# A change to a kernel

A Trainium2 kernel in raw Bass for eight cores. Each change is traced through the code before it is run; then its result is given, and at the end why.

## The inputs

From the reference program:

~~~python
kernel_name = 'mk_prb_d1_jaxref_1024_c22093'
def setup_inputs(seed: int = 0):
    np.random.seed(seed)
    _w = jnp.asarray
    def _L0_attn_setup():
        import jax, jax.numpy as jnp
        import numpy as np
        BSZ, T, DM, N = (8, 4096, 1024, 64)
        LN_EPS = 1e-05
        key = jax.random.key(seed)
        ks = jax.random.split(key, 7)
        return {'x': jax.random.normal(ks[0], (BSZ, T, DM), jnp.float32), 'log_A': jax.random.normal(ks[1], (DM, N), jnp.float32) * 0.01 - 4.0, 'B_param': jax.random.normal(ks[2], (DM, N), jnp.float32) * 0.01, 'C_param': jax.random.normal(ks[3], (DM, N), jnp.float32) * 0.01, 'D_param': jnp.ones((DM,), jnp.float32), 'log_dt': jax.random.normal(ks[4], (DM,), jnp.float32) * 0.01 - 4.0, 'ln_gamma': jnp.ones((DM,), jnp.float32), 'ln_beta': jnp.zeros((DM,), jnp.float32), 'W_out': jax.random.normal(ks[5], (DM, DM), jnp.float32) / np.sqrt(DM).astype(np.float32), 'b_out': jnp.zeros((DM,), jnp.float32)}
    _L0_attn_in = _L0_attn_setup()
    def _L0_ffn_setup():
        import jax, jax.numpy as jnp
        import numpy as np
        EMB = 1024
        FF = 4 * EMB
        def _ternary(w):
            scale = jnp.maximum(jnp.mean(jnp.abs(w)), 1e-08)
            w_t = jnp.clip(jnp.round(w / scale), -1.0, 1.0)
            return w + jax.lax.stop_gradient(w_t - w)
        key = jax.random.key(seed)
        kx, k1, k2, kb1, kb2 = jax.random.split(key, 5)
        x = jax.random.normal(kx, (4, 2048, EMB), dtype=jnp.float32)
        lim1 = 1.0 / np.sqrt(EMB)
        lim2 = 1.0 / np.sqrt(FF)
        W1 = jax.random.uniform(k1, (FF, EMB), jnp.float32, -lim1, lim1)
        b1 = jax.random.uniform(kb1, (FF,), jnp.float32, -lim1, lim1)
        W2 = jax.random.uniform(k2, (EMB, FF), jnp.float32, -lim2, lim2)
        b2 = jax.random.uniform(kb2, (EMB,), jnp.float32, -lim2, lim2)
        return {'x': x, 'W1': W1, 'b1': b1, 'W2': W2, 'b2': b2}
    _L0_ffn_in = _L0_ffn_setup()
    _d = {
        "L0_attn_x": _L0_attn_in["x"],
        "L0_attn_log_A": _L0_attn_in["log_A"],
        "L0_attn_B_param": _L0_attn_in["B_param"],
        "L0_attn_C_param": _L0_attn_in["C_param"],
        "L0_attn_D_param": _L0_attn_in["D_param"],
        "L0_attn_log_dt": _L0_attn_in["log_dt"],
        "L0_attn_ln_gamma": _L0_attn_in["ln_gamma"],
        "L0_attn_ln_beta": _L0_attn_in["ln_beta"],
        "L0_attn_W_out": _L0_attn_in["W_out"],
        "L0_attn_b_out": _L0_attn_in["b_out"],
        "L0_ffn_W1": _L0_ffn_in["W1"],
        "L0_ffn_b1": _L0_ffn_in["b1"],
        "L0_ffn_W2": _L0_ffn_in["W2"],
        "L0_ffn_b2": _L0_ffn_in["b2"],
    }
    _x0 = _d["L0_attn_x"]
    _d["L0_attn_x"] = jax.random.normal(jax.random.fold_in(jax.random.key(seed), 1), (8, 2048, 1024), dtype=_x0.dtype)
    del _x0
    return _d
~~~

## The kernel

This version passes the check below. Parts that the changes do not touch are left out, as marked.

~~~python
import math
import numpy as np
from contextlib import ExitStack
import concourse.bass as bass
import concourse.mybir as mybir
from concourse.bass_utils import run_bass_kernel_spmd
F32 = mybir.dt.float32
BF16 = mybir.dt.bfloat16
FP8 = mybir.dt.float8e4
U8 = mybir.dt.uint8
U32 = mybir.dt.uint32
AF = mybir.ActivationFunctionType
ALU = mybir.AluOpType
AX = mybir.AxisListType
T, D, NS, L, M, FF = 2048, 1024, 64, 128, 16, 4096
NU = 4
KX = 5
NKX = KX + 1
PAIRS = [(k, j) for k in range(NKX) for j in range(k + 1)]
NR = len(PAIRS)
NV = NR + NKX + 1
RW = 64
LAM0 = math.exp(-8.0)
TSn = 2048.0
EPS = 1e-5
NB, BT, NF, NP = 4, 512, 32, 16
ONE8, MINUS8 = 56.0, 184.0
NRES = 7
W1_ORDER = [7, 8, 9, 0, 10, 11, 1, 12, 13, 2, 14, 3, 4, 15, 5, 6]
W1_RANK = {p: i for i, p in enumerate(W1_ORDER)}
STREAM_SLOT = {7: 2, 8: 1, 9: 0, 10: 2, 11: 1, 12: 0, 13: 1, 14: 0, 15: 0}
STREAM_PREV = {10: 7, 11: 8, 12: 9, 13: 11, 14: 12, 15: 14}
STREAM_USE = {p: sum(1 for q in STREAM_SLOT if q < p and STREAM_SLOT[q] == STREAM_SLOT[p])
              for p in STREAM_SLOT}
NMR = 2 * NKX
CW = 256 + (NKX + 1) * NMR
RWID = 3 * 512 + 3 * 128
K_ORDER = [0, 1, NU] + list(range(2, NU))
BC_ORDER = [NU] + list(range(NU))
CUTS = [slice(0, 512), slice(512, 1024)]
LAST_CUTS = [slice(0, 512), slice(512, 768), slice(768, 1024)]
W2_ORDER = list(range(3, NP)) + [0, 1, 2]
def _host_constants():
# ... lines 44 to 62 left out
    rr = np.arange(T, dtype=np.float64)
    for k in range(NKX):
        cWE[NR + k, :] = np.cumsum(np.exp(-LAM0 * rr) * (rr / TSn) ** k / math.factorial(k))
    cWE[NR + NKX, :] = 1.0
    c["cQ"] = cQ.astype(np.float32)
    c["cWE"] = cWE.astype(np.float32)
    cC = np.zeros((128, CW))
    for hf in range(2):
        cC[64 * hf:64 * hf + 64, hf * 128:(hf + 1) * 128] = 1.0
        for k in range(NKX):
            cC[64 * hf:64 * hf + 64, 256 + k * NMR + 2 * k + hf] = 1.0
    cC[0:NMR, 256 + NKX * NMR:] = np.eye(NMR)
    c["cC"] = cC.astype(np.float32)
    c["cID"] = np.eye(128, dtype=np.float32)
    return c
def build_nc():
    nc = bass.Bass("TRN2", target_bir_lowering=False)
    def din(name, shape):
        return nc.dram_tensor(name, shape, F32, kind="ExternalInput")
    x_in = din("x", [T, D])
    abc_in = din("abc", [128, 3 * 512])
    rows_in = din("rows", [2, RWID])
    par_in = din("par", [128, NF + 24])
    wo_in = din("wo", [4, 128, 2048])
    bout = din("bout", [D])
    w1_in = din("w1", [NP, 128, 2048])
    w2_in = din("w2", [NP, 128, 2048])
    b2 = din("b2", [D])
    cP_in = din("cP", [128, (NU + 1) * 128])
    cQ_in = din("cQ", [128, M * NR])
    cWE_in = din("cWE", [NV, M * 128])
    cC_in = din("cC", [128, CW])
    cID_in = din("cID", [128, 128])
    out_t = nc.dram_tensor("out", [T, D], F32, kind="ExternalOutput")
    scr_yw = nc.dram_tensor("scr_yw", [T, D], F32)
    scr_t = nc.dram_tensor("scr_t", [128, 1], F32)
    cur = [16512]
    def place(size):
        at = cur[0]
        cur[0] = at + (size + 31) // 32 * 32
        assert cur[0] <= 229344, cur[0]
        return at
    def at(name, cols, dt, offset):
        return nc.alloc_sbuf_tensor_at(name, [128, cols], dt, offset=offset)
    a_W1Q = place(32768)
    a_W2Q = place(32768)
# ... lines 109 to 140 left out
    S = at("S", 8 * NR, F32, a_H1 + 30720)
# ... lines 142 to 144 left out
    yws = [at(f"yws{i}", D, F32, a_H2 + 16384 + 4096 * i) for i in range(2)]
    PF = at("PF", (NU + 1) * 128, F32, a_H2 + 28672)
    wv = [at("wv0", M * 128, BF16, a_H2 + 24576), at("wv1", M * 128, BF16, a_R)]
    PP = [at(f"PP{i}", (NU + 1) * 128, BF16, a_R + 4096 + 1280 * i) for i in range(2)]
# ... lines 149 to 151 left out
    lB, lC = lBC[:, 0:512], lBC[:, 512:1024]
    dte = at("dte", 512, F32, a_W2Q + 6144)
    lG = at("lG", 512, F32, a_W2Q + 8192)
    mrow = at("mrow", 512, F32, a_W2Q + 10240)
    rD = at("rD", 512, BF16, a_XT + 4096)
    selb = at("selb", 256, BF16, a_XT + 5120)
    wk = [at(f"wk{k}", 512, F32, a_W2Q + 12288 + 2048 * k) for k in range(NKX)]
    wg = [at(f"wg{k}", 512, F32, a_W2Q + 24576 + 2048 * k) for k in range(NU)]
    gh = at("gh", 512, F32, a_XT + 2048)
    rows = at("rows", RWID, F32, a_XT + 6144)
    cC = at("cCs", CW, F32, a_XT + 14336)
    xr = [at(f"xr{i}", D, F32, a_XT + 8192 * i) for i in range(2)]
    yr = [at(f"yr{i}", D, F32, a_XT + 4096 + 8192 * i) for i in range(2)]
    bo_bc = at("bo_bc", D, F32, a_XT + 16384)
# ... lines 166 to 171 left out
    def small(name, cols, dt=F32):
        return at(name, cols, dt, place(cols * (2 if dt == BF16 else 4)))
# ... lines 174 to 194 left out
    nc.const_aps.register(F32, 0.0, cst[:, 0:1])
    nc.const_aps.register(F32, 1.0, cst[:, 1:2])
    pX = nc.alloc_psum_tensor("pX", [128, 1024], F32)
    pQ = nc.alloc_psum_tensor("pQ", [128, 1024], F32)
    pY = nc.alloc_psum_tensor("pY", [128, 1024], F32)
    pW = nc.alloc_psum_tensor("pW", [128, 1024], F32)
    ptile = [pX, pQ, pY, pW]
    pA = [t_[:, hf * 512:(hf + 1) * 512] for t_ in ptile for hf in range(2)]
    xbank = [pX[:, 0:512].bitcast(BF16), pX[:, 512:1024].bitcast(BF16)]
    vbank = pQ[:, 512:1024].bitcast(BF16)
    st = ExitStack()
    def sem(name):
        return st.enter_context(nc.semaphore(name))
    def out_psum(e, n, cs):
        return ptile[0][:, 0:256] if n == 2 else ptile[e % 4][:, cs]
    def bc_row(t, off, n=128, width=D):
        return bass.AP(t, off, [[0, n], [1, width]])
    with st:
        d_rows = sem("d_rows")
        d_cC = sem("d_cC")
        d_lA = sem("d_lA")
# ... lines 216 to 235 left out
        s_cst = sem("s_cst")
        s_zero = sem("s_zero")
        s_row = sem("s_row")
        s_exp = sem("s_exp")
        s_w = sem("s_w")
        s_rD = sem("s_rD")
        s_gh = sem("s_gh")
        s_wg = sem("s_wg")
        s_bc = sem("s_bc")
        s_gm = sem("s_gm")
        s_mrow = sem("s_mrow")
        s_mev = sem("s_mev")
        s_mom = sem("s_mom")
        s_var = sem("s_var")
# ... lines 250 to 254 left out
        s_xTev = sem("s_xTev")
# ... lines 256 to 262 left out
        s_yTev = sem("s_yTev")
        s_wout = sem("s_wout")
        s_yWev = sem("s_yWev")
# ... lines 266 to 276 left out
        with nc.Block() as blk:
            @blk.sync
            def _(sy):
                sy.dma_start(rows[0:2, :], rows_in.ap()).then_inc(d_rows, 16)
                sy.dma_start(lA[:, :], abc_in.ap()[:, 0:512]).then_inc(d_lA, 16)
                sy.dma_start(lBC[:, :], abc_in.ap()[:, 512:1536]).then_inc(d_abc, 16)
                for c in range(4):
                    sy.dma_start(gx[c][:, :],
                                 x_in.ap()[c * 128:(c + 1) * 128, :]).then_inc(d_x[c], 16)
                def load_x(c):
                    sy.wait_ge(s_xn, c - 3)
                    sy.dma_start(gx[c % 4][:, :],
                                 x_in.ap()[c * 128:(c + 1) * 128, :]).then_inc(d_xl[c % 4], 16)
                def load_w1_sum(p):
                    src = w1_in.ap()[p, :, :]
                    if p < 3:
                        sy.dma_start(res1[p][:, :], src).then_inc(d_res1[p], 16)
                    elif p < NRES:
                        if p == 3:
                            sy.wait_ge(s_mom, 1)
                        sy.dma_start(kr[p - 3][:, :], src).then_inc(d_kr[p - 3], 16)
                    else:
                        sl = STREAM_SLOT[p]
                        if p in STREAM_PREV:
                            sy.wait_ge(s_ab1, W1_RANK[STREAM_PREV[p]] + 1)
                        sy.dma_start(rw[sl][:, :], src).then_inc(d_rw[sl], 16)
                load_x(4)
                load_x(5)
# ... lines 305 to 325 left out
                def load_w2_sum(i):
                    if i < 4:
                        sy.wait_ge(s_q1, 3 + i + 1)
                    else:
                        sy.wait_ge(s_ab2, i - 3)
                    sy.dma_start(kr[i % 4][:, :],
                                 w2_in.ap()[W2_ORDER[i], :, :]).then_inc(d_kr[i % 4], 16)
                def load_w2(n):
                    if n == 0:
                        sy.wait_ge(s_mm1, NF)
                    elif n == 1:
                        sy.wait_ge(s_ssm, M)
                    elif n == 2:
                        sy.wait_ge(s_mm1, 2 * NF)
                    else:
                        sy.wait_ge(s_q2, n + 1)
                    sy.dma_start(p2[n % 3][:, :], w2_in.ap()[3 + n, :, :]).then_inc(d_p2[n % 3], 16)
# ... lines 343 to 357 left out
                def load_xy(e):
                    sl = slice(e * 128, (e + 1) * 128)
                    if e >= 2:
                        sy.wait_ge(s_ep, e - 1)
                    else:
                        sy.wait_ge(s_q2, NP)
                    sy.dma_start(xr[e % 2][:, :], x_in.ap()[sl, :]).then_inc(d_xr[e % 2], 16)
                    sy.dma_start(yr[e % 2][:, :], scr_yw.ap()[sl, :]).then_inc(d_yr[e % 2], 16)
# ... lines 366 to 380 left out
            def _(gp):
                gp.memset(wv[0][:, :], 0.0)
                gp.memset(wv[1][:, :], 0.0)
                gp.memset(Va[0][:, :], 0.0)
                gp.memset(Va[1][:, :], 0.0).then_inc(s_zero, 1)
                gp.dma_start(cID[:, :], cID_in.ap()).then_inc(d_cid, 16)
                gp.dma_start(cQ[:, :], cQ_in.ap()).then_inc(d_tab, 16)
                gp.dma_start(PF[:, :], cP_in.ap()).then_inc(d_tab, 16)
                gp.wait_ge(s_zero, 1)
                gp.dma_start(wv[0][0:NV, :], cWE_in.ap()).then_inc(d_we, 16)
                gp.dma_start(wv[1][RW:RW + NV, :], cWE_in.ap()).then_inc(d_we, 16)
                gp.wait_ge(d_x[1], 16)
                for q in range(4):
                    gp.dma_start(woT[:, q * 2048:(q + 1) * 2048],
                                 wo_in.ap()[q, :, :]).then_inc(d_wo[q // 2], 16)
                def store_yw(i):
                    gp.wait_ge(s_yWev, i + 1)
                    gp.dma_start(scr_yw.ap()[i * 128:(i + 1) * 128, :],
                                 yws[i % 2][:, :]).then_inc(d_yw[i % 2], 16)
                for i in range(M):
                    store_yw(i)
            @blk.scalar
            def _(ac):
                ac.dma_start(cC[:, :], cC_in.ap()).then_inc(d_cC, 16)
                ac.dma_start(par[:, :], par_in.ap()).then_inc(d_par, 16)
                ac.wait_ge(s_cst, 1)
                ac.activation(dump[:, 0:1], cst[:, 0:1], AF.Exp)
                ac.wait_ge(d_lA, 16)
                ac.activation(lA[:, :], lA[:, :], AF.Exp).then_inc(s_exp, 1)
                ac.wait_ge(s_row, 1)
                ac.activation(dte[:, :], pY[:, 0:512], AF.Exp).then_inc(s_exp, 1)
                ac.wait_ge(s_row, 2)
                ac.activation(gh[:, :], pQ[:, 0:512], AF.Copy, bias=0.0,
                              scale=1.0).then_inc(s_gh, 1)
                ac.activation(dump[:, 1:2], cst[:, 0:1], AF.Sqrt, bias=cst[:, 2:3])
                mv3 = mv.ap().rearrange("p (c two) -> p c two", two=2)
                def gm_evict(i):
                    k = BC_ORDER[i]
                    ac.wait_ge(s_bc, i + 1)
                    ps = pW if i % 2 == 0 else pY
                    ac.activation(gm[k][:, :], ps[:, :], AF.Copy, bias=0.0,
                                  scale=1.0).then_inc(s_gm, 1)
                def sqrt1(g):
                    ac.wait_ge(s_var, g + 1)
                    ac.activation(sd.ap().unsqueeze(2)[:, 2 * g:2 * g + 2, :],
                                  mv3[:, 2 * g:2 * g + 2, 1:2], AF.Sqrt,
                                  bias=cst[:, 2:3]).then_inc(s_sq1, 1)
                def sqrt2(g):
                    ac.wait_ge(s_rs, g + 1)
                    ac.activation(sd2[:, 2 * g:2 * g + 2], y2[:, 2 * g:2 * g + 2], AF.Sqrt,
                                  bias=cst[:, 2:3]).then_inc(s_sq2, 1)
                def normalise(c):
                    ac.wait_ge(s_rs, c // 2 + 1)
                    if c >= 4:
                        ac.wait_ge(s_Q, c - 3)
                    ac.activation(xn[c % 4][:, :], gx[c % 4][:, :], AF.Identity,
                                  bias=sb[:, c:c + 1],
                                  scale=rstd[:, c:c + 1]).then_inc(s_xn, 1)
                def xT_evict(c):
                    ac.wait_ge(s_T, c + 1)
                    if c == 8:
                        ac.wait_ge(s_ab1, W1_RANK[10] + 1)
                    if c == 12:
                        ac.wait_ge(s_ab1, W1_RANK[13] + 1)
                    ac.activation(xT[:, c * 1024:(c + 1) * 1024], xbank[c % 2],
                                  AF.Copy, bias=0.0, scale=1.0).then_inc(s_xTev, 1)
                def VT_evict(c):
                    ac.wait_ge(s_vtr, c + 1)
                    if c >= 2:
                        ac.wait_ge(s_ssm, c - 1)
                    ac.activation(VTs[c % 2][:, :], vbank[:, 0:512], AF.Copy,
                                  bias=0.0, scale=1.0).then_inc(s_vt, 1)
                def abs1(n):
                    p = W1_ORDER[n]
# ... lines 455 to 469 left out
                def yT_evict(i):
                    ac.wait_ge(s_ssm, i + 1)
                    if i >= 2:
                        ac.wait_ge(s_wout, i - 1)
                    ac.activation(yT[i % 2][:, :], pY[:, :], AF.Copy,
                                  bias=0.0, scale=1.0).then_inc(s_yTev, 1)
                def yW_evict(i):
                    ac.wait_ge(s_wout, i + 1)
                    if i >= 2:
                        ac.wait_ge(d_yw[i % 2], 16 * (i // 2))
                    ac.activation(yws[i % 2][:, :], pW[:, :], AF.Copy,
                                  bias=0.0, scale=1.0).then_inc(s_yWev, 1)
                gm_evict(0)
                gm_evict(1)
                gm_evict(2)
                sqrt1(0)
                gm_evict(3)
                normalise(0)
                gm_evict(4)
                sqrt2(0)
                normalise(1)
                xT_evict(0)
                ac.wait_ge(s_mrow, 1)
                ac.activation(mrow[0:NMR, :], pQ[0:NMR, 512:1024], AF.Copy, bias=0.0,
                              scale=1.0).then_inc(s_mev, 1)
                xT_evict(1)
                sqrt1(1)
                VT_evict(0)
                normalise(2)
                sqrt2(1)
                for c in range(M):
                    yT_evict(c)
                    if c + 2 < M:
                        xT_evict(c + 2)
# ... lines 504 to 518 left out
                def gelu(b, f):
                    n = b * NF + f
                    ac.wait_ge(s_mm1, n + 1)
                    ac.activation(h[b][:, f * BT:(f + 1) * BT], pA[n % 8], AF.Gelu,
                                  bias=b1s[:, f:f + 1]).then_inc(s_gelu, 1)
                def abs2(i):
                    ac.wait_ge(d_kr[i % 4], 16 * (i // 4 + 2))
                    if i < 13:
                        dst = kr[i % 4]
                    else:
                        ac.wait_ge(s_ab2, i)
                        dst = junk
                    ac.activation(dst[:, :], kr[i % 4][:, :], AF.Abs,
                                  accum_out=ab2[:, i:i + 1]).then_inc(s_ab2, 1)
# ... lines 533 to 540 left out
            def _(dv):
# ... lines 542 to 547 left out
                mv3 = mv.ap().rearrange("p (c two) -> p c two", two=2)
                def stats(c):
                    if c < 4:
                        dv.wait_ge(d_x[c], 16)
                    else:
                        dv.wait_ge(d_xl[c % 4], 16 * (c // 4))
                    dv.bn_stats(bns[:, c * 12:c * 12 + 6], gx[c % 4][:, 0:512])
                    dv.bn_stats(bns[:, c * 12 + 6:c * 12 + 12], gx[c % 4][:, 512:1024])
                def aggregate(g):
                    dv.bn_aggr(mv[:, 4 * g:4 * g + 2], bns[:, 24 * g:24 * g + 12])
                    dv.bn_aggr(mv[:, 4 * g + 2:4 * g + 4],
                               bns[:, 24 * g + 12:24 * g + 24]).then_inc(s_var, 1)
                def stats_pair(g):
                    stats(2 * g)
                    stats(2 * g + 1)
                    dv.drain()
                    aggregate(g)
                def finish_pair(g):
                    cs = slice(2 * g, 2 * g + 2)
                    dv.wait_ge(s_sq1, g + 1)
                    dv.reciprocal(rstd[:, cs], sd[:, cs])
                    dv.drain()
                    dv.tensor_tensor(vt1.ap().unsqueeze(2)[:, cs, :], mv3[:, cs, 1:2],
                                     rstd.ap().unsqueeze(2)[:, cs, :], ALU.mult)
                    dv.scalar_tensor_tensor(sb.ap().unsqueeze(2)[:, cs, :], mv3[:, cs, 0:1], -1.0,
                                            rstd.ap().unsqueeze(2)[:, cs, :],
                                            ALU.mult, ALU.mult)
                    dv.drain()
                    dv.tensor_tensor(y2[:, cs], vt1[:, cs], rstd[:, cs],
                                     ALU.mult).then_inc(s_rs, 1)
                    dv.tensor_scalar(sa[:, cs], rstd[:, cs], 1.0, None, ALU.add)
                def finish_pair2(g):
                    cs = slice(2 * g, 2 * g + 2)
                    dv.wait_ge(s_sq2, g + 1)
                    dv.reciprocal(rstd2[:, cs], sd2[:, cs])
                    dv.drain()
                def power(k):
                    dv.tensor_tensor(wk[k][:, :], wk[k - 1][:, :], lG[:, :],
                                     ALU.mult).then_inc(s_w, 1)
                def times_gamma(k):
                    dv.tensor_tensor(wg[k][:, :], wk[k][:, :], gh[:, :],
                                     ALU.mult).then_inc(s_wg, 1)
                dv.wait_ge(d_rows, 16)
                dv.tensor_tensor(rD[0:2, :], rows[0:2, 512:1024], rows[0:2, 1024:1536], ALU.mult)
                dv.tensor_copy(selb[0:2, :], rows[0:2, 1664:1920]).then_inc(s_rD, 1)
                dv.wait_ge(s_exp, 2)
                dv.tensor_tensor(lA[:, :], lA[:, :], dte[:, :], ALU.mult)
                dv.wait_ge(d_abc, 16)
                dv.tensor_tensor(lB, lB, dte[:, :], ALU.mult)
                dv.drain()
                dv.tensor_tensor(wk[0][:, :], lC, lB, ALU.mult).then_inc(s_w, 1)
                dv.tensor_scalar(lG[:, :], lA[:, :], LAM0, -TSn, ALU.subtract, ALU.mult)
                dv.drain()
                dv.wait_ge(s_gh, 1)
                times_gamma(0)
                power(1)
                dv.drain()
                times_gamma(1)
                power(2)
                dv.drain()
                times_gamma(2)
                stats(0)
                stats(1)
                dv.drain()
                aggregate(0)
                power(3)
                dv.drain()
                times_gamma(3)
                power(4)
                dv.drain()
                power(5)
                finish_pair(0)
                v3 = [Va[i].ap().rearrange("p (b r) -> p b r", r=RW) for i in range(2)]
                m3 = mst.ap().rearrange("p (b r) -> p b r", r=NR)
                S3 = S.ap().rearrange("p (b r) -> p b r", r=NR)
                q3 = pQ[:, 0:8 * NR].rearrange("p (b r) -> p b r", r=NR)
                def make_u(c):
                    dv.wait_ge(s_xn, c + 1)
                    if c >= 2:
                        dv.wait_ge(s_ssm, c - 1)
                    for k in K_ORDER:
                        if c == 0:
                            dv.wait_ge(s_gm, BC_ORDER.index(k) + 1)
                        dv.tensor_tensor(u[c % 2][k][:, :], xn[c % 4][:, :], gm[k][:, :], ALU.mult)
                    if c == 0:
                        finish_pair2(0)
                        dv.wait_ge(d_tab, 32)
                    dv.tensor_scalar(cQs[c % 2][:, :], cQ[:, c * NR:(c + 1) * NR],
                                     rstd2[:, c:c + 1], None, ALU.mult)
                    dv.tensor_scalar(PP[c % 2][:, :], PF[:, :], rstd2[:, c:c + 1], None,
                                     ALU.mult).then_inc(s_u, 1)
                def make_V(c):
                    dv.wait_ge(s_Q, c)
                    if c == 1:
                        dv.tensor_copy(S3[:, :, :], q3).then_inc(s_S, 1)
                    else:
                        dv.tensor_tensor(S3[:, :, :], S3[:, :, :], q3, ALU.add).then_inc(s_S, 1)
                    dv.drain()
                    if c >= 2:
                        dv.wait_ge(s_vtr, c - 1)
                    dv.tensor_tensor(v3[c % 2][:, :, 0:NR], S3[:, :, :], m3[:, :, :],
                                     ALU.mult).then_inc(s_vm, 1)
                make_u(0)
                stats(2)
                stats(3)
                dv.drain()
                aggregate(1)
                make_u(1)
                finish_pair(1)
                mom = pQ[:, 0:8 * NKX].rearrange("p (k b) -> p k b", b=8)
                dv.wait_ge(s_mom, 1)
                dv.wait_ge(d_par, 16)
                dv.wait_ge(s_zero, 1)
                for i in range(2):
                    dv.tensor_tensor(
                        v3[i][:, :, NR:NR + NKX],
                        mom.rearrange("p k b -> p b k"),
                        bet8.unsqueeze(2).to_broadcast([128, 8, NKX]), ALU.mult)
                    dv.tensor_tensor(v3[i][:, :, NR + NKX:NR + NKX + 1],
                                     D8.unsqueeze(2), bet8.unsqueeze(2), ALU.mult)
                for k in range(NKX):
                    r0 = k * (k + 1) // 2
                    inst = dv.tensor_tensor(
                        m3[:, :, r0:r0 + k + 1],
                        mom[:, k, :].unsqueeze(2).to_broadcast([128, 8, k + 1]),
                        gam8.unsqueeze(2).to_broadcast([128, 8, k + 1]), ALU.mult)
                inst.then_inc(s_vm, 1)
                finish_pair2(1)
                for c in range(M):
                    if c % 2 == 1 and c // 2 + 2 < 8:
                        finish_pair(c // 2 + 2)
                    if c + 1 < M:
                        make_V(c + 1)
                    if 2 <= c + 1 < M:
# ... lines 682 to 684 left out
                    if c % 2 == 1 and c // 2 + 2 < 8:
                        finish_pair2(c // 2 + 2)
                def set_threshold(src, o):
                    dv.tensor_scalar(thr[:, o:o + 1], src, 1.0 / (FF * D), 1e-8,
                                     ALU.mult, ALU.max)
                    dv.drain()
                    dv.tensor_scalar(thr[:, o + 1:o + 2], thr[:, o:o + 1], 0.5, None, ALU.mult)
                    dv.tensor_scalar(thr[:, o + 2:o + 3], thr[:, o:o + 1], -0.5, None, ALU.mult)
                    dv.drain()
                def quant(src, dst8, dstw, p, o, done):
                    cs = slice(p * 2048, (p + 1) * 2048)
                    ws = slice(p * 512, (p + 1) * 512)
                    dv.tensor_scalar(mb[p % 2][:, :], src[:, :], thr[:, o + 2:o + 3], MINUS8,
                                     ALU.is_lt, ALU.mult)
                    dv.tensor_scalar(dst8[:, cs], src[:, :], thr[:, o + 1:o + 2], ONE8,
                                     ALU.is_gt, ALU.mult)
                    dv.drain()
                    dv.tensor_tensor(dstw[:, ws], dstw[:, ws], mbw[p % 2],
                                     ALU.bitwise_or).then_inc(done, 1)
# ... lines 704 to 734 left out
                for e in range(M):
# ... lines 736 to 746 left out
                    for n, cs in enumerate(LAST_CUTS if e == M - 1 else CUTS):
                        dv.wait_ge(s_mm2, 2 * e + n + 1)
                        inst = dv.tensor_tensor(osb[i][:, cs], out_psum(e, n, cs), xr[i][:, cs],
                                                ALU.add)
                        if e == M - 1 or n == 1:
                            inst.then_inc(s_ep, 1)
            @blk.tensor
            def _(te):
                def bc_pair(ps, src):
                    for hf in range(2):
                        inst = te.matmul(ps[:, hf * 512:(hf + 1) * 512],
                                         cC[:, hf * 128:(hf + 1) * 128], src[:, :],
                                         start=True, stop=True)
                    inst.then_inc(s_bc, 1)
                def transpose_x(c):
                    te.wait_ge(s_xn, c + 1)
                    if c >= 2:
                        te.wait_ge(s_xTev, c - 1)
                    for b in range(8):
                        inst = te.transpose(xbank[c % 2][:, b * 128:(b + 1) * 128],
                                            xn[c % 4][:, b * 128:(b + 1) * 128], cID[:, :])
                    inst.then_inc(s_T, 1)
                def chunk_Q(c):
                    te.wait_ge(s_u, c + 1)
                    if c >= 1:
                        te.wait_ge(s_S, c)
                    for b in range(8):
                        inst = te.matmul(pQ[:, b * NR:(b + 1) * NR],
                                         xn[c % 4][:, b * 128:(b + 1) * 128], cQs[c % 2][:, :],
                                         start=True, stop=True)
                    inst.then_inc(s_Q, 1)
                def transpose_V(c):
                    te.wait_ge(s_vm, c + 1)
                    if c >= 1:
                        te.wait_ge(s_vt, c)
                    for i in range(4):
                        inst = te.transpose(vbank[:, i * 128:(i + 1) * 128],
                                            Va[c % 2][:, i * 128:(i + 1) * 128], cID[:, :])
                    inst.then_inc(s_vtr, 1)
                def ssm_local(c):
                    te.wait_ge(s_u, c + 1)
                    if c >= 1:
                        te.wait_ge(s_yTev, c)
                    for hb in range(2):
                        for k in K_ORDER:
                            for b in range(4 * hb, 4 * hb + 4):
                                bs = slice(b * 128, (b + 1) * 128)
                                te.matmul(pY[:, bs], u[c % 2][k][:, bs],
                                          PP[c % 2][:, k * 128:(k + 1) * 128],
                                          start=(k == 0 and b == 4 * hb), stop=False)
                def ssm_state(c):
                    te.wait_ge(s_vt, c + 1)
                    for b in range(8):
                        inst = te.matmul(pY[:, b * 128:(b + 1) * 128],
                                         VTs[c % 2][:, (b // 2) * 128:(b // 2 + 1) * 128],
                                         wv[b % 2][:, c * 128:(c + 1) * 128],
                                         start=False, stop=(b % 4 == 3))
                    inst.then_inc(s_ssm, 1)
                def wout(i):
                    te.wait_ge(s_yTev, i + 1)
                    if i >= 1:
                        te.wait_ge(s_yWev, i)
                    for hf in range(2):
                        if i == 0:
                            te.wait_ge(d_wo[hf], 32)
                        for b in range(8):
                            q = hf * 4096 + b * 512
                            inst = te.matmul(pW[:, hf * 512:(hf + 1) * 512],
                                             yT[i % 2][:, b * 128:(b + 1) * 128],
                                             woT[:, q:q + 512],
                                             start=(b == 0), stop=(b == 7))
                    inst.then_inc(s_wout, 1)
                te.wait_ge(d_rows, 16)
                for i, dst in enumerate((pY[:, 0:512], pQ[:, 0:512])):
                    te.matmul(dst, rows[0:2, 1536:1664], rows[0:2, i * 512:(i + 1) * 512],
                              start=True, stop=True).then_inc(s_row, 1)
                te.wait_ge(s_rD, 1)
                for hf in range(2):
                    inst = te.matmul(pW[:, hf * 512:(hf + 1) * 512],
                                     selb[0:2, hf * 128:(hf + 1) * 128], rD[0:2, :],
                                     start=True, stop=True)
                inst.then_inc(s_bc, 1)
                def moment(k):
                    te.wait_ge(s_w, k + 1)
                    inst = te.matmul(pQ[0:NMR, 512:1024], cC[:, 256 + k * NMR:256 + (k + 1) * NMR],
                                     wk[k][:, :], start=(k == 0), stop=(k == NKX - 1))
                    if k == NKX - 1:
                        inst.then_inc(s_mrow, 1)
                def moment_columns():
                    te.wait_ge(s_mev, 1)
                    mom = pQ[:, 0:8 * NKX].rearrange("p (k h j) -> p j k h", h=2, j=4)
                    for j in range(4):
                        inst = te.matmul(mom[:, j, :, :], mrow[0:NMR, j * 128:(j + 1) * 128],
                                         cC[0:NMR, 256 + NKX * NMR:CW], start=True, stop=True)
                    inst.then_inc(s_mom, 1)
                te.wait_ge(d_cC, 16)
                moment(0)
                te.wait_ge(s_exp, 2)
                for k in range(NU):
                    te.wait_ge(s_wg, k + 1)
                    if k >= 1:
                        te.wait_ge(s_gm, k)
                    bc_pair(pY if k % 2 == 0 else pW, wg[k])
                te.wait_ge(d_cid, 16)
                transpose_x(0)
                for k in range(1, NKX):
                    moment(k)
                transpose_x(1)
                te.wait_ge(s_gh, 1)
                moment_columns()
                te.wait_ge(s_gm, NU + 1)
                te.wait_ge(d_we, 32)
                for c in range(M):
                    if c >= 1 and c + 1 < M:
                        chunk_Q(c)
                    ssm_local(c)
                    if c == 0:
                        transpose_V(0)
                        chunk_Q(0)
                    ssm_state(c)
                    if c + 2 < M:
                        transpose_x(c + 2)
                    if c + 1 < M:
                        transpose_V(c + 1)
                    if c >= 1:
# ... lines 872 to 874 left out
                te.matmul(pQ[:, 0:1], onesf[:, :], tot[:, 0:1],
                          start=True, stop=True).then_inc(s_sc, 1)
                wout(M - 1)
                def mm1(b, f):
                    n = b * NF + f
                    if b == 0:
                        te.wait_ge(s_q1, f // 2 + 1)
                    if n == 0:
                        te.wait_ge(s_xTev, M)
                    if n == 3:
                        te.wait_ge(s_vt, M)
                    if n == 4:
                        te.wait_ge(s_yTev, M)
                    if n == 6:
                        te.wait_ge(s_yWev, M)
                    if n >= 8:
                        te.wait_ge(s_gelu, n - 7)
                    x3 = xT[:, b * 4096:(b + 1) * 4096].rearrange("p (c k t) -> p k c t", c=4, k=8)
                    for k in range(8):
                        inst = te.matmul(pA[n % 8],
                                         w1q8[:, f * 1024 + k * 128:f * 1024 + (k + 1) * 128],
                                         x3[:, k, :, :], start=(k == 0), stop=(k == 7))
                    inst.then_inc(s_mm1, 1)
                def mm2(b):
                    for tk in range(4):
# ... lines 900 to 905 left out
                        for n, cs in enumerate(cuts):
                            if n == 2:
                                te.wait_ge(s_ep, M - 3)
                            for f in range(NF):
                                if e == 0 and cs.start == 0 and f % 2 == 0:
                                    te.wait_ge(s_q2, f // 2 + 1)
                                inst = te.matmul(
# ... lines 913 to 915 left out
                                    start=(f == 0), stop=(f == NF - 1))
                            inst.then_inc(s_mm2, 1)
                for b in range(NB):
                    for f in range(NF):
# ... lines 920 to 927 left out
    def halves(a):
        return a.reshape(2, 512, NS).transpose(0, 2, 1).reshape(128, 512)
    def cols(a):
        return a.reshape(8, 128).T
# ... lines 932 to 966 left out
~~~

## The check

Each version is built for the chip and then run in the instruction-level simulator with its race detector on. The run must end, and the outputs must be finite and agree with the reference within bounds. A version can fail by a data race, a semaphore race, a deadlock, NaN or inf, wrong values, a read of memory that it has not written, or a refusal by the build. The simulator fills memory that was never written with NaN and refuses most reads of bytes that still belong to an earlier tile. The race detector takes semaphore waits and drains, with what follows from them, as order. Queue order serves between TensorE's matmuls and transposes, except in the row-tile case below; on another engine it does not order a compute instruction's write after an earlier compute instruction's read, whatever the distance. It also counts as data races, when nothing orders them, two engines on one PSUM bank and 32-partition quadrant, reads included; two matmuls from different row tiles of one tiling mode into one bank and quadrant; and two Pool instructions in which different Q7 cores both read or both write the same 16 partitions, the cores being counted from each operand's start partition. A wait on an engine's compute instruction covers its earlier compute instructions. Most reads of SBUF or PSUM bytes last written under another tensor's name are refused, padding included.

## Change 1, to the kernel above

~~~diff
--- before.py
+++ after.py
@@ -33,7 +33,7 @@
 STREAM_USE = {p: sum(1 for q in STREAM_SLOT if q < p and STREAM_SLOT[q] == STREAM_SLOT[p])
               for p in STREAM_SLOT}
 NMR = 2 * NKX
-CW = 256 + (NKX + 1) * NMR
+CW = (NKX + 1) * NMR
 RWID = 3 * 512 + 3 * 128
 K_ORDER = [0, 1, NU] + list(range(2, NU))
 BC_ORDER = [NU] + list(range(NU))
@@ -68,10 +68,13 @@
     c["cWE"] = cWE.astype(np.float32)
     cC = np.zeros((128, CW))
     for hf in range(2):
-        cC[64 * hf:64 * hf + 64, hf * 128:(hf + 1) * 128] = 1.0
         for k in range(NKX):
-            cC[64 * hf:64 * hf + 64, 256 + k * NMR + 2 * k + hf] = 1.0
-    cC[0:NMR, 256 + NKX * NMR:] = np.eye(NMR)
+            cC[64 * hf:64 * hf + 64, k * NMR + 2 * k + hf] = 1.0
+    cC[0:NMR, NKX * NMR:] = np.eye(NMR)
+    cS = np.zeros((2 * NU, 2 * NU * 128))
+    for r in range(2 * NU):
+        cS[r, r * 128:(r + 1) * 128] = 1.0
+    c["cS"] = cS.astype(np.float32)
     c["cC"] = cC.astype(np.float32)
     c["cID"] = np.eye(128, dtype=np.float32)
     return c
@@ -92,6 +95,7 @@
     cQ_in = din("cQ", [128, M * NR])
     cWE_in = din("cWE", [NV, M * 128])
     cC_in = din("cC", [128, CW])
+    cS_in = din("cS", [2 * NU, 2 * NU * 128])
     cID_in = din("cID", [128, 128])
     out_t = nc.dram_tensor("out", [T, D], F32, kind="ExternalOutput")
     scr_yw = nc.dram_tensor("scr_yw", [T, D], F32)
@@ -156,7 +160,8 @@
     rD = at("rD", 512, BF16, a_XT + 4096)
     selb = at("selb", 256, BF16, a_XT + 5120)
     wk = [at(f"wk{k}", 512, F32, a_W2Q + 12288 + 2048 * k) for k in range(NKX)]
-    wg = [at(f"wg{k}", 512, F32, a_W2Q + 24576 + 2048 * k) for k in range(NU)]
+    sel8 = at("sel8", 2 * NU * 128, BF16, a_W2Q + 24576)
+    mrg = at("mrg", 512, BF16, a_W2Q + 26624)
     gh = at("gh", 512, F32, a_XT + 2048)
     rows = at("rows", RWID, F32, a_XT + 6144)
     cC = at("cCs", CW, F32, a_XT + 14336)
@@ -199,7 +204,8 @@
     pY = nc.alloc_psum_tensor("pY", [128, 1024], F32)
     pW = nc.alloc_psum_tensor("pW", [128, 1024], F32)
     ptile = [pX, pQ, pY, pW]
-    pA = [t_[:, hf * 512:(hf + 1) * 512] for t_ in ptile for hf in range(2)]
+    pA = [t_[:, hf * 512:(hf + 1) * 512] for t_ in (pQ, pY, pW, pX) for hf in range(2)]
+    pO = [pX if i == M - 1 else pW for i in range(M)]
     xbank = [pX[:, 0:512].bitcast(BF16), pX[:, 512:1024].bitcast(BF16)]
     vbank = pQ[:, 512:1024].bitcast(BF16)
     st = ExitStack()
@@ -239,8 +245,9 @@
         s_exp = sem("s_exp")
         s_w = sem("s_w")
         s_rD = sem("s_rD")
-        s_gh = sem("s_gh")
-        s_wg = sem("s_wg")
+        d_gh = sem("d_gh")
+        d_sel = sem("d_sel")
+        s_mrg = sem("s_mrg")
         s_bc = sem("s_bc")
         s_gm = sem("s_gm")
         s_mrow = sem("s_mrow")
@@ -280,6 +287,7 @@
                 sy.dma_start(rows[0:2, :], rows_in.ap()).then_inc(d_rows, 16)
                 sy.dma_start(lA[:, :], abc_in.ap()[:, 0:512]).then_inc(d_lA, 16)
                 sy.dma_start(lBC[:, :], abc_in.ap()[:, 512:1536]).then_inc(d_abc, 16)
+                sy.wait_ge(d_lA, 16)
                 for c in range(4):
                     sy.dma_start(gx[c][:, :],
                                  x_in.ap()[c * 128:(c + 1) * 128, :]).then_inc(d_x[c], 16)
@@ -294,6 +302,7 @@
                     elif p < NRES:
                         if p == 3:
                             sy.wait_ge(s_mom, 1)
+                            sy.wait_ge(s_bc, NU + 1)
                         sy.dma_start(kr[p - 3][:, :], src).then_inc(d_kr[p - 3], 16)
                     else:
                         sl = STREAM_SLOT[p]
@@ -384,6 +393,7 @@
                 gp.memset(Va[0][:, :], 0.0)
                 gp.memset(Va[1][:, :], 0.0).then_inc(s_zero, 1)
                 gp.dma_start(cID[:, :], cID_in.ap()).then_inc(d_cid, 16)
+                gp.dma_start(sel8[0:2 * NU, :], cS_in.ap()).then_inc(d_sel, 16)
                 gp.dma_start(cQ[:, :], cQ_in.ap()).then_inc(d_tab, 16)
                 gp.dma_start(PF[:, :], cP_in.ap()).then_inc(d_tab, 16)
                 gp.wait_ge(s_zero, 1)
@@ -401,6 +411,8 @@
                     store_yw(i)
             @blk.scalar
             def _(ac):
+                ac.dma_start(gh[0:2 * NU, :], bass.AP(rows_in, 512, [[0, NU], [RWID, 2], [1, 512]])
+                             ).then_inc(d_gh, 16)
                 ac.dma_start(cC[:, :], cC_in.ap()).then_inc(d_cC, 16)
                 ac.dma_start(par[:, :], par_in.ap()).then_inc(d_par, 16)
                 ac.wait_ge(s_cst, 1)
@@ -409,9 +421,6 @@
                 ac.activation(lA[:, :], lA[:, :], AF.Exp).then_inc(s_exp, 1)
                 ac.wait_ge(s_row, 1)
                 ac.activation(dte[:, :], pY[:, 0:512], AF.Exp).then_inc(s_exp, 1)
-                ac.wait_ge(s_row, 2)
-                ac.activation(gh[:, :], pQ[:, 0:512], AF.Copy, bias=0.0,
-                              scale=1.0).then_inc(s_gh, 1)
                 ac.activation(dump[:, 1:2], cst[:, 0:1], AF.Sqrt, bias=cst[:, 2:3])
                 mv3 = mv.ap().rearrange("p (c two) -> p c two", two=2)
                 def gm_evict(i):
@@ -477,24 +486,24 @@
                     ac.wait_ge(s_wout, i + 1)
                     if i >= 2:
                         ac.wait_ge(d_yw[i % 2], 16 * (i // 2))
-                    ac.activation(yws[i % 2][:, :], pW[:, :], AF.Copy,
+                    ac.activation(yws[i % 2][:, :], pO[i][:, :], AF.Copy,
                                   bias=0.0, scale=1.0).then_inc(s_yWev, 1)
                 gm_evict(0)
+                ac.wait_ge(s_mrow, 1)
+                ac.activation(mrow[0:NMR, :], pQ[0:NMR, 512:1024], AF.Copy, bias=0.0,
+                              scale=1.0).then_inc(s_mev, 1)
                 gm_evict(1)
+                sqrt1(0)
                 gm_evict(2)
-                sqrt1(0)
+                normalise(0)
                 gm_evict(3)
-                normalise(0)
                 gm_evict(4)
                 sqrt2(0)
                 normalise(1)
                 xT_evict(0)
-                ac.wait_ge(s_mrow, 1)
-                ac.activation(mrow[0:NMR, :], pQ[0:NMR, 512:1024], AF.Copy, bias=0.0,
-                              scale=1.0).then_inc(s_mev, 1)
+                VT_evict(0)
                 xT_evict(1)
                 sqrt1(1)
-                VT_evict(0)
                 normalise(2)
                 sqrt2(1)
                 for c in range(M):
@@ -584,9 +593,6 @@
                 def power(k):
                     dv.tensor_tensor(wk[k][:, :], wk[k - 1][:, :], lG[:, :],
                                      ALU.mult).then_inc(s_w, 1)
-                def times_gamma(k):
-                    dv.tensor_tensor(wg[k][:, :], wk[k][:, :], gh[:, :],
-                                     ALU.mult).then_inc(s_wg, 1)
                 dv.wait_ge(d_rows, 16)
                 dv.tensor_tensor(rD[0:2, :], rows[0:2, 512:1024], rows[0:2, 1024:1536], ALU.mult)
                 dv.tensor_copy(selb[0:2, :], rows[0:2, 1664:1920]).then_inc(s_rD, 1)
@@ -598,24 +604,20 @@
                 dv.tensor_tensor(wk[0][:, :], lC, lB, ALU.mult).then_inc(s_w, 1)
                 dv.tensor_scalar(lG[:, :], lA[:, :], LAM0, -TSn, ALU.subtract, ALU.mult)
                 dv.drain()
-                dv.wait_ge(s_gh, 1)
-                times_gamma(0)
                 power(1)
                 dv.drain()
-                times_gamma(1)
                 power(2)
                 dv.drain()
-                times_gamma(2)
+                power(3)
                 stats(0)
+                power(4)
                 stats(1)
-                dv.drain()
+                power(5)
                 aggregate(0)
-                power(3)
-                dv.drain()
-                times_gamma(3)
-                power(4)
-                dv.drain()
-                power(5)
+                dv.wait_ge(s_mrow, 1)
+                dv.wait_ge(d_gh, 16)
+                dv.tensor_tensor(mrg[0:2 * NU, :], pQ[0:2 * NU, 512:1024], gh[0:2 * NU, :],
+                                 ALU.mult).then_inc(s_mrg, 1)
                 finish_pair(0)
                 v3 = [Va[i].ap().rearrange("p (b r) -> p b r", r=RW) for i in range(2)]
                 m3 = mst.ap().rearrange("p (b r) -> p b r", r=NR)
@@ -647,13 +649,6 @@
                         dv.wait_ge(s_vtr, c - 1)
                     dv.tensor_tensor(v3[c % 2][:, :, 0:NR], S3[:, :, :], m3[:, :, :],
                                      ALU.mult).then_inc(s_vm, 1)
-                make_u(0)
-                stats(2)
-                stats(3)
-                dv.drain()
-                aggregate(1)
-                make_u(1)
-                finish_pair(1)
                 mom = pQ[:, 0:8 * NKX].rearrange("p (k b) -> p k b", b=8)
                 dv.wait_ge(s_mom, 1)
                 dv.wait_ge(d_par, 16)
@@ -672,6 +667,13 @@
                         mom[:, k, :].unsqueeze(2).to_broadcast([128, 8, k + 1]),
                         gam8.unsqueeze(2).to_broadcast([128, 8, k + 1]), ALU.mult)
                 inst.then_inc(s_vm, 1)
+                make_u(0)
+                make_u(1)
+                stats(2)
+                stats(3)
+                dv.drain()
+                aggregate(1)
+                finish_pair(1)
                 finish_pair2(1)
                 for c in range(M):
                     if c % 2 == 1 and c // 2 + 2 < 8:
@@ -752,10 +754,11 @@
                             inst.then_inc(s_ep, 1)
             @blk.tensor
             def _(te):
-                def bc_pair(ps, src):
+                def bc_pair(ps, k):
                     for hf in range(2):
+                        r = 2 * k + hf
                         inst = te.matmul(ps[:, hf * 512:(hf + 1) * 512],
-                                         cC[:, hf * 128:(hf + 1) * 128], src[:, :],
+                                         sel8[0:2 * NU, r * 128:(r + 1) * 128], mrg[0:2 * NU, :],
                                          start=True, stop=True)
                     inst.then_inc(s_bc, 1)
                 def transpose_x(c):
@@ -804,22 +807,23 @@
                     inst.then_inc(s_ssm, 1)
                 def wout(i):
                     te.wait_ge(s_yTev, i + 1)
-                    if i >= 1:
+                    if i == M - 1:
+                        te.wait_ge(s_xTev, M)
+                    elif i >= 1:
                         te.wait_ge(s_yWev, i)
                     for hf in range(2):
                         if i == 0:
                             te.wait_ge(d_wo[hf], 32)
                         for b in range(8):
                             q = hf * 4096 + b * 512
-                            inst = te.matmul(pW[:, hf * 512:(hf + 1) * 512],
+                            inst = te.matmul(pO[i][:, hf * 512:(hf + 1) * 512],
                                              yT[i % 2][:, b * 128:(b + 1) * 128],
                                              woT[:, q:q + 512],
                                              start=(b == 0), stop=(b == 7))
                     inst.then_inc(s_wout, 1)
                 te.wait_ge(d_rows, 16)
-                for i, dst in enumerate((pY[:, 0:512], pQ[:, 0:512])):
-                    te.matmul(dst, rows[0:2, 1536:1664], rows[0:2, i * 512:(i + 1) * 512],
-                              start=True, stop=True).then_inc(s_row, 1)
+                te.matmul(pY[:, 0:512], rows[0:2, 1536:1664], rows[0:2, 0:512],
+                          start=True, stop=True).then_inc(s_row, 1)
                 te.wait_ge(s_rD, 1)
                 for hf in range(2):
                     inst = te.matmul(pW[:, hf * 512:(hf + 1) * 512],
@@ -828,7 +832,7 @@
                 inst.then_inc(s_bc, 1)
                 def moment(k):
                     te.wait_ge(s_w, k + 1)
-                    inst = te.matmul(pQ[0:NMR, 512:1024], cC[:, 256 + k * NMR:256 + (k + 1) * NMR],
+                    inst = te.matmul(pQ[0:NMR, 512:1024], cC[:, k * NMR:(k + 1) * NMR],
                                      wk[k][:, :], start=(k == 0), stop=(k == NKX - 1))
                     if k == NKX - 1:
                         inst.then_inc(s_mrow, 1)
@@ -837,32 +841,33 @@
                     mom = pQ[:, 0:8 * NKX].rearrange("p (k h j) -> p j k h", h=2, j=4)
                     for j in range(4):
                         inst = te.matmul(mom[:, j, :, :], mrow[0:NMR, j * 128:(j + 1) * 128],
-                                         cC[0:NMR, 256 + NKX * NMR:CW], start=True, stop=True)
+                                         cC[0:NMR, NKX * NMR:CW], start=True, stop=True)
                     inst.then_inc(s_mom, 1)
                 te.wait_ge(d_cC, 16)
-                moment(0)
+                for k in range(NKX):
+                    moment(k)
                 te.wait_ge(s_exp, 2)
-                for k in range(NU):
-                    te.wait_ge(s_wg, k + 1)
-                    if k >= 1:
-                        te.wait_ge(s_gm, k)
-                    bc_pair(pY if k % 2 == 0 else pW, wg[k])
+                te.wait_ge(d_sel, 16)
+                te.wait_ge(s_mrg, 1)
+                bc_pair(pY, 0)
+                te.wait_ge(s_gm, 1)
+                bc_pair(pW, 1)
+                moment_columns()
+                te.wait_ge(s_gm, 2)
+                bc_pair(pY, 2)
+                te.wait_ge(s_gm, 3)
+                bc_pair(pW, 3)
                 te.wait_ge(d_cid, 16)
                 transpose_x(0)
-                for k in range(1, NKX):
-                    moment(k)
+                transpose_V(0)
                 transpose_x(1)
-                te.wait_ge(s_gh, 1)
-                moment_columns()
+                chunk_Q(0)
                 te.wait_ge(s_gm, NU + 1)
                 te.wait_ge(d_we, 32)
                 for c in range(M):
                     if c >= 1 and c + 1 < M:
                         chunk_Q(c)
                     ssm_local(c)
-                    if c == 0:
-                        transpose_V(0)
-                        chunk_Q(0)
                     ssm_state(c)
                     if c + 2 < M:
                         transpose_x(c + 2)
@@ -879,12 +884,12 @@
                     n = b * NF + f
                     if b == 0:
                         te.wait_ge(s_q1, f // 2 + 1)
-                    if n == 0:
-                        te.wait_ge(s_xTev, M)
-                    if n == 3:
+                    if n == 1:
                         te.wait_ge(s_vt, M)
+                    if n == 2:
+                        te.wait_ge(s_yTev, M)
                     if n == 4:
-                        te.wait_ge(s_yTev, M)
+                        te.wait_ge(s_yWev, M - 1)
                     if n == 6:
                         te.wait_ge(s_yWev, M)
                     if n >= 8:
~~~

### Trace

1. Diff in order.
- `CW` = 7*12 = 84 (was 340). Host table `cC` re-based; new `cS` [8, 1024] and `cS_in`.
- `wg` goes; `sel8` (BF16, 2048 B at a_W2Q+24576) and `mrg` (BF16, 1024 B at +26624) come.
- `pA` order is now pQ, pY, pW, pX; `pO` sends output 15 of `wout` to pX.
- `s_gh`, `s_wg` go; `d_gh`, `d_sel`, `s_mrg` come.
- SP: `wait_ge(d_lA, 16)` before the x loads; `wait_ge(s_bc, NU + 1)` before kr[0].
- Pool: casting DMA into `sel8`.
- ACT: DMA into `gh[0:8]`; the gh eviction is removed; `mrow` eviction moves after `gm_evict(0)`; VT_evict(0) moves earlier.
- DVE: `times_gamma` goes; powers interleave with stats, with drains removed; `mrg` is computed from pQ; the moment section precedes make_u(0).
- PE: `bc_pair` from sel8 and mrg; all moments first; transpose_V(0) and chunk_Q(0) earlier; wout(15) and mm1 waits altered.

2. Tables and space. `sel8` ends at +26624 and `mrg` at +27648, inside the old wg span that ended at +32768, so nothing grows. `cC` slices k*12 to (k+1)*12 for k = 0..5 end at 72; the identity occupies 72:84, read as `cC[0:NMR, NKX * NMR:CW]`. Indices agree.

3. Who writes the new operands? `sel8[0:8]` comes from a Pool DMA that casts F32 to BF16, which the Trainium skill puts on GpSimd only; PE waits `d_sel` 16. `gh[0:8]` comes from an F32 ACT DMA with source [[0,4],[RWID,2],[1,512]] at offset 512: row 2k+hf gets rows[hf, 512:1024], the gamma operand used before. Element counts are 4*2*512 = 8*512. DVE waits `d_gh` 16. How the host passes `cS` lies in the left-out `kernel` lines; no guess is made.

4. Broadcast arithmetic. The moment matmuls put row 2k+hf in pQ partitions 0..11. `mrg` multiplies rows 0..7 by gamma, and selector row r=2k+hf broadcasts it over 128 partitions. The old form summed 64 partitions of wk*gamma; gamma is constant over the states, so the values match up to bf16 rounding of `mrg`. Matmul operands are both BF16 with K=8. Legal.

5. Do the new waits deadlock? PE: s_row 1, s_bc 1, moments on s_w 1..6, then s_mrg. DVE: the six powers need d_x[0] and d_x[1], which SP issues after d_lA; then s_mrow 1, d_gh, and s_mrg 1. ACT: gm_evict(0) on s_bc 1, then s_mrow, s_mev 1, gm_evict(1) on s_bc 2. PE issues bc_pair(pY,0) after s_mrg and waits s_gm 1, which exists. moment_columns needs s_mev 1, already given. sqrt1(0) needs s_var 1 from aggregate(0). bc_pair(pY,2) waits s_gm 2; gm_evict(2) waits s_bc 3 from bc_pair(pW,1). normalise(0) needs s_rs 1, which follows s_sq1 1. VT_evict(0) needs transpose_V(0), hence s_vm 1, hence s_mom and d_par. make_u(0) needs s_xn 1, the gm tiles and s_sq2 1. No cycle appears.

6. pQ bank 1 (columns 512:1024), partitions 0..31. After the last moment raises s_mrow, two readers exist. ACT: `ac.wait_ge(s_mrow, 1)` then `ac.activation(mrow[0:NMR, :], pQ[0:NMR, 512:1024], ...)`, partitions 0..11. DVE: `dv.wait_ge(s_mrow, 1)`, `dv.wait_ge(d_gh, 16)`, then `dv.tensor_tensor(mrg[0:2 * NU, :], pQ[0:2 * NU, 512:1024], ...)`, partitions 0..7. Does anything order them?
- ACT before DVE needs a DVE wait on s_mev or a later ACT result. DVE's last waits on ACT compute are `s_exp` 2; `s_sq1` stands in finish_pair(0), after the read. `d_gh` is a DMA issued at ACT's start and proves nothing about the eviction.
- DVE before ACT needs an ACT wait on s_mrg or something behind it. ACT's waits up to the eviction are s_cst, d_lA, s_row 1, s_bc 1 and s_mrow 1. s_bc 1 comes from the rD matmul, before mrg.
- PE waits on both, s_mrg directly and s_mev in moment_columns, but only afterwards.
The two reads are unordered. The Trainium skill's PSUM page says ScalarE read with VectorE read in one bank and quadrant raises PSUM_COLLISION, identical bytes included, with readers getting wrong data. The check counts reads too. This is a conflict.

7. DVE without drains. Order: power(3), two bn_stats, power(4), two bn_stats, power(5), aggregate(0). power(4) reads wk[3], power(5) reads wk[4], and bn_aggr reads bns with power(5) between. The d_x waits say nothing of DVE. The Trainium skill's Vector page measures that one intervening op removes the stale read, so silicon may be right; whether the detector accepts that distance is not stated. A second possible race, weaker than step 6.

8. Moment section moved. `mom` reads pQ bank 0 on DVE after s_mom. PE's next write there is chunk_Q(0), behind s_u 1, which DVE raises after those reads. transpose_V(0) overwrites pQ bank 1 after PE passed s_mrg and s_mev, so both earlier reads are finished. Both closed for PE.

9. pY and pW rotation: bc_pair(pW,1) follows s_gm 1 (rD tile evicted), bc_pair(pY,2) follows s_gm 2, bc_pair(pW,3) follows s_gm 3. kr[0] loads on SP now wait s_bc 5, so PE's reads of sel8 and mrg are past.

10. Tail. wout(15) writes pX after s_xTev 16, which also gives mm1 its xT. mm1 n=0 and n=1 are on pQ (s_q1, s_vt 16), n=2 on pY (s_yTev 16), n=4 on pW (s_yWev 15, eviction 14 being the last from pW), n=6 on pX (s_yWev 16). Each first write has its wait. mm2's opening lines are partly left out.

11. Ranking. Step 6 is missing an edge on every schedule and uses one bank and one quadrant. It comes early, long before any output. Step 7 is only possible and falls in the same class. Deadlock, space and values closed on the printed lines. The forecast is a data race: the ACT `mrow` eviction against the DVE `mrg` read of pQ bank 1.

Verdict before the run: it fails with a data race (chance of passing: 5 in 100).

### Result

The version failed with a data race.

~~~text
RaceCondition: Single-core race (core 0)
READ(wk3_123) without proper synchronization with prior op WRITE(wk3_123) which is DVE instruction #15, but this READ is only synchronized with DVE instructions through #14.
Prior Instruction I-1067 : DVE TensorTensor out=[dt.float32@wk3_123_set:[[512, 128], [1, 512]]] in=[dt.float32@wk2_122_set:[[512, 128], [1, 512]], dt.float32@lG_116_set:[[512, 128], [1, 512]]] op=AluOpType.mult  update:S[s_w]++1
Current Instruction I-1071 : DVE TensorTensor out=[dt.float32@wk4_124_set:[[512, 128], [1, 512]]] in=[dt.float32@wk3_123_set:[[512, 128], [1, 512]], dt.float32@lG_116_set:[[512, 128], [1, 512]]] op=AluOpType.mult  update:S[s_w]++1
~~~

## Trying a fix

Step 7: I-1071 is `power(4)` reading `wk3_123`, which I-1067, `power(3)` and DVE instruction #15, wrote; the reader is synchronized through #14. `power(5)` and `aggregate(0)` repeat the slip. Drains must return. The step 6 bank clash also needs mending: `s_mev` orders its readers.

~~~diff
--- before.py
+++ after.py
@@ -611,9 +611,11 @@
                 power(3)
                 stats(0)
+                dv.drain()
                 power(4)
                 stats(1)
+                dv.drain()
                 power(5)
                 aggregate(0)
-                dv.wait_ge(s_mrow, 1)
+                dv.wait_ge(s_mev, 1)
                 dv.wait_ge(d_gh, 16)
                 dv.tensor_tensor(mrg[0:2 * NU, :], pQ[0:2 * NU, 512:1024], gh[0:2 * NU, :],
~~~

The first drain covers `wk[3]`; the second covers `wk[4]` and both halves of `bns`, so `aggregate(0)` is ordered too. Waiting for `s_mev` puts the DVE read of pQ bank 1 after the ACT read, and through it after the moments. ACT reaches that eviction on `s_bc` 1 and `s_mrow` 1, so no cycle forms. The remaining risk is the tail: the new `pA` order meets left-out waits in `mm2`. Chance of passing: 77 in 100.

The patched version failed with a data race.

~~~text
PsumBankConflict: PSUM bank conflict (core 0): Activation READ(pX) and the earlier PE WRITE(pX) both use PSUM bank 0, partitions 0-31, and nothing orders them: the earlier instruction is PE instruction #2394 and engine Activation is only synchronized with PE instructions through #2374. Two engines may not access one 2048-byte PSUM bank within the same 32-partition quadrant at the same time, reads included and whether or not their bytes overlap (here partitions 0-127 on PE and 0-127 on Activation): the bank is one single-ported RAM per partition and the hardware does not arbitrate. On trn2 the NEFF runs to completion and NRT reports TRAINIUM_NC_ERROR_TYPE_PSUM_COLLISION (NRT_EXEC_COMPLETED_WITH_ERR, code 1004), a colliding read can return corrupted data and a colliding Activation or DVE write is mostly dropped; measured for every pairing of a PE write, an Activation read or write and a DVE read or write in one block, clean across quadrants and across banks. Order the two with a semaphore wait, or put them on different banks. (neuron-cc's scheduler fences such pairs, in a pass concours
~~~

### A second try, on top of the first

The `wk3_123` race is gone, and a fault it hid shows. Activation reads pX bank 0 while the earlier PE write, #2394, is unordered; the synchronized count, #2374, is Activation's. Counting printed PE instructions gives 1358 before `mm1`; with eight per call and no others between, n = 126 ends at #2374. So the reader is `gelu` 126, and #2394 falls in the opening of `mm2`, whose e = 0 tile is `ptile[0]`, pX. The change moved pX from first to last in `pA`: its final uses moved from n = 120, 121 to 126, 127. The left-out `mm2` wait likely still fits the old order. PE must wait for all 128 evictions before leaving `mm1`; one wait there covers both pX banks and anything left out before `mm2`. The message is cut at its end.

~~~diff
--- before.py
+++ after.py
@@ -903,4 +903,6 @@
                                          x3[:, k, :, :], start=(k == 0), stop=(k == 7))
                     inst.then_inc(s_mm1, 1)
+                    if n == NB * NF - 1:
+                        te.wait_ge(s_gelu, NB * NF)
                 def mm2(b):
                     for tk in range(4):
~~~

After the last `mm1`, PE waits for `s_gelu` 128, so no later matmul can meet a Gelu read in any bank, the second half of pX included. `gelu` 127 needs `s_mm1` 128, already signalled by the preceding instruction, so the wait does not block its own cause. A deadlock would need a left-out ACT wait before that eviction on later PE work; the printed `abs2` has none. A further hidden fault in left-out lines is the larger risk. Chance of passing: 85 in 100.

The patched version passed the check.

The run passes with all four edits, which stand in two hunks, none tested alone; nothing was run on a chip. "Drains must return" is too strong: DVE waits on `s_w` would also order the `wk` reads. "Counting printed PE instructions" leans on left-out `wout` calls. "PE must wait for all 128 evictions" overstates: e = 0, n = 0 needs 127. A wait for 127 there and one for 128 at n = 1 inside `mm2` would also order both reads.

## Why change 1 failed

The rule comes from the check's text, which takes waits and drains as order. On DVE, queue order or two unrelated instructions between do not replace them. The passing kernel before the change had a drain after each of `power(3)` and `power(4)`, and one before `aggregate(0)`.

The second fault falls under the bank rule: when PE reuses a PSUM bank and quadrant, the last read of it by another engine must be ordered before the write, by a wait or by what follows from one. Before the change, `pA` and `ptile` used the tiles in one order, so the tile that `mm2` took first was also the one that Gelu finished first of the last eight. The change reordered `pA` alone. The waits at the opening of `mm2` are left out, so that they fitted only the old order is inferred from the message and the passing run.

For a chip, the Trainium skill's VectorE page measured that one intervening DVE op removes the stale read, and here two stand between. The first pair is therefore likely only the checker's objection, although the page gives no guarantee for these exact ops (not run). The late Gelu read against the `mm2` write is a collision on a chip as well, by the PSUM page, whenever the two overlap.

The trace in hindsight. The outcome was right, but the leading cause was another pair. Step 6 decided it; the reported pair stood in step 7, as "power(4) reads wk[3]". Step 11 is false in "Step 7 is only possible": no wait or drain orders that read on any schedule. The result settles step 7's doubt about distance. Step 5 is false in "the six powers need d_x[0] and d_x[1]": there are five `power` calls, and only `power(4)` and `power(5)` come after a `stats` call.

Step 6's unordered ACT and DVE reads of pQ columns 512:1024 follow from the printed code, but no run reports them. On a chip the PSUM page makes such overlapping reads a collision. The patched version does not have this fault: `dv.wait_ge(s_mev, 1)` puts the DVE read after the eviction.

Step 10 missed the fault that the first try uncovered. It checked the first `mm1` write to each bank, and those waits hold, but not the last Gelu reads against the first tile of `mm2`. It noted that the opening lines of `mm2` are partly left out; the printed `ptile` and the new `pA` already showed that the two orders no longer agreed.

To carry over. When a reordering of VectorE work removes drains, pair each read with its producer on that engine, and each overwrite with the earlier read, and find a drain or completion wait between them; two unrelated instructions between did not count for this detector. When a new engine starts reading a PSUM bank and quadrant, order it against the other engine's read too. When a rotation over banks is reordered, recheck its last reads against the next phase's first writes, not only its own first writes.
